# A change to a kernel

A Trainium2 kernel in raw Bass. Each change is traced through the code before it is run; then its result is given, and at the end why.

## The inputs

From the reference program:

~~~python
kernel_name = 'mk_xattn_ffn_d1_seqx_r4_8eb517'
~~~

The reference program's inputs, by name, type and shape:

~~~text
x: float32 [16, 256, 256]
ctx_1024: float32 [16, 256, 256]
L0_xattn_Wq1: float32 [256, 512]
L0_xattn_Wk1: float32 [256, 512]
L0_xattn_Wv1: float32 [256, 512]
L0_xattn_Wk2: float32 [256, 512]
L0_xattn_Wv2: float32 [256, 512]
L0_xattn_Wo: float32 [512, 256]
L0_xattn_bo: float32 [256]
L0_ffn_shared_w1: float32 [512, 256]
L0_ffn_shared_w2: float32 [256, 512]
L0_ffn_expert_w1: float32 [8, 512, 256]
L0_ffn_expert_w2: float32 [8, 256, 512]
L0_ffn_router_w: float32 [8, 256]
L0_ffn_ln_gamma: float32 [256]
L0_ffn_ln_beta: float32 [256]
~~~

## The kernel

This version passes the check below. Parts that the changes do not touch are left out, as marked.

~~~python
from contextlib import ExitStack
import concourse.bass as bass
from concourse import mybir
F32 = mybir.dt.float32
F16 = mybir.dt.float16
F32R = mybir.dt.float32r
I32 = mybir.dt.int32
U32 = mybir.dt.uint32
ALU = mybir.AluOpType
ACT = mybir.ActivationFunctionType
AX = mybir.AxisListType
P = 128
B, T, D = 16, 256, 256
HEADS, DH = 8, 64
INNER = HEADS * DH
KEYS = 2 * T
DC = D // P
IC = INNER // P
TB = T // P
KB = KEYS // P
UNITS = TB * HEADS
E, FW = 8, 512
FC = FW // P
EPS = 1e-5
QSCALE = DH ** -0.5
HSCALE = 16.0
RSCALE = 64.0
WSCALE = 64.0
TILES = B * TB
SLOTS = TILES + E - 1
RING = 8
OUTS = 4
ABSENT = 8192
FC_CTX, V2, FC_X, V3, Q0, Q1, K0, K1, K2, K3, V0, QUANT, V1 = range(13)
FRONT_AT = {0: FC_CTX, 2: V2, 3: FC_X, 5: V3, 6: Q0, 8: Q1, 9: K0, 10: K1, 11: K2, 12: K3, 13: V0, 14: QUANT, 15: V1}
FRONT = 13
SPLIT = 12
OT0, WO0, OT1, WO1, HT, UP0, UP1, DOWN = range(8)
TAIL_AT = {3: OT0, 4: WO0, 6: OT1, 7: WO1, 10: HT, 13: UP0, 14: UP1}
DOWN_AT = 2
TAIL = 8
HT_AT = next(u for u in TAIL_AT if TAIL_AT[u] == HT)
# ... lines 43 to 52 stand in the diff
def xattn_ffn(nc, x, ctx_in, wq1, wk1, wv1, wk2, wv2, wo, bo, sw1, sw2, ew1, ew2, router_w, gamma, beta, out):
    rows = nc.dram_tensor("rows", [B * T, 2 * D], F32, kind="Internal").ap()
    with ExitStack() as ctx:
        def sb(name, shape, dt):
            return ctx.enter_context(nc.sbuf_tensor(name, shape, dt))
        def bank(name):
            return ctx.enter_context(nc.psum_tensor(name, [P, 512], F32))
        def sem(name):
            return ctx.enter_context(nc.semaphore(name))
        ident = sb("ident", [P, P], F32)
# ... lines 63 to 66 left out
        minus_half = sb("minus_half", [P, TB], F32)
# ... lines 68 to 74 left out
        up_scale = sb("up_scale", [P, E + 1, FC], F32)
# ... lines 76 to 79 left out
        bo_row = sb("bo_row", [P, D], F32)
        rw_hi = sb("rw_hi", [P, DC, E], F16)
        rw_lo = sb("rw_lo", [P, DC, E], F16)
        x_in = sb("x_in", [P, TB, D], F32)
        c_in = sb("c_in", [P, TB, D], F32)
        x1 = sb("x1", [P, TB, D], F32)
        st1 = sb("st1", [P, TB, 6], F32)
        mv1 = sb("mv1", [P, TB, 2], F32)
        ve1 = sb("ve1", [P, TB], F32)
        rs1 = sb("rs1", [P, TB], F32)
        neg_mean1 = sb("neg_mean1", [P, TB], F32)
# ... lines 91 to 100 stand in the diff
        w_abs = sb("w_abs", [P, FC], F32)
# ... lines 102 to 111 stand in the diff
        ot_hi = sb("ot_hi", [P, IC, P], F16)
        ot_lo = sb("ot_lo", [P, IC, P], F16)
        xb = sb("xb", [P, TB, D], F32)
        x2 = sb("x2", [P, TB, D], F32)
        st2 = sb("st2", [P, TB, 6], F32)
        mv2 = sb("mv2", [P, TB, 2], F32)
        ve2 = sb("ve2", [P, TB], F32)
        rs2 = sb("rs2", [P, TB], F32)
        neg_mean2 = sb("neg_mean2", [P, TB], F32)
        shift2 = sb("shift2", [P, TB], F32)
        row = sb("row", [P, TB, 2 * D], F32)
        ht = sb("ht", [P, DC, T], F32)
        ht_hi = sb("ht_hi", [P, DC, T], F16)
        ht_lo = sb("ht_lo", [P, DC, T], F16)
        logits = sb("logits", [P, TILES, E], F32)
        th = sb("th", [P, 2, T], F32)
        gate = [sb(f"gate{i}", [P, 2, T], F32) for i in range(2)]
        g_hi = sb("g_hi", [P, FC, T], F16)
# ... lines 130 to 137 stand in the diff
        const_ready = sem("const_ready")
        weights_in = [sem(f"weights_in{i}") for i in range(6)]
# ... lines 140 to 145 left out
        prep_free = sem("prep_free")
        rw_hi_ready = sem("rw_hi_ready")
        diag_ready = sem("diag_ready")
        x_loaded = sem("x_loaded")
        c_loaded = sem("c_loaded")
        stats1 = sem("stats1")
        var1 = sem("var1")
        ve1_ready = sem("ve1_ready")
        rs1_ready = sem("rs1_ready")
        shift1_ready = sem("shift1_ready")
        x1_ready = sem("x1_ready")
# ... lines 157 to 164 stand in the diff
        scale_ready = sem("scale_ready")
        half_ready = sem("half_ready")
        half_up_ready = sem("half_up_ready")
        sign_ready = sem("sign_ready")
        tern_ready = sem("tern_ready")
        tern_moved = sem("tern_moved")
# ... lines 171 to 179 stand in the diff
        t_full = sem("t_full")
        route_full = sem("route_full")
# ... lines 182 to 185 left out
        xr_loaded = sem("xr_loaded")
        xb_ready = sem("xb_ready")
# ... lines 188 to 190 left out
        ve2_ready = sem("ve2_ready")
        rs2_ready = sem("rs2_ready")
        shift2_ready = sem("shift2_ready")
        hn_ready = sem("hn_ready")
        h_hi_ready = sem("h_hi_ready")
        h_lo_ready = sem("h_lo_ready")
        th_ready = sem("th_ready")
        gate_ready = sem("gate_ready")
        gated = sem("gated")
        g_hi_ready = sem("g_hi_ready")
        g_lo_ready = sem("g_lo_ready")
        shared_ready = sem("shared_ready")
        r_ready = sem("r_ready")
        rows_stored = sem("rows_stored")
# ... lines 205 to 232 left out
        def at_least(eng, s, value):
            if isinstance(value, int) and value <= 0:
                return
            eng.wait_ge(s, value)
# ... lines 237 to 251 left out
        def is_static(b):
            return isinstance(b, int)
        def has_front(b):
            return not is_static(b) or b + 1 < B
        def has_attention(b):
            return not is_static(b) or 0 <= b < B
        def has_tail(b):
            return not is_static(b) or 1 <= b <= B
        def has_down(b):
            return not is_static(b) or b >= 2
        def units_of(b):
            return range(UNITS)
        def matrix_of(f):
            return 1 if is_static(f) and f == 0 else f + 2
        def split_product(o, pairs):
            terms = [t for (lh, ll, rh, rl) in pairs for t in ((lh, rh), (lh, rl), (ll, rh))]
            for n, (l, r) in enumerate(terms):
                mm = nc.tensor.matmul(o, l, r, start=(n == 0), stop=(n == len(terms) - 1))
            return mm
        x_v = x.rearrange("b (t p) d -> b p t d", p=P)
        c_v = ctx_in.rearrange("b (t p) d -> b p t d", p=P)
        rows_v = rows.rearrange("(b t p) d -> b p t d", p=P, t=TB)
        ew1_v = ew1.rearrange("e (c p) d -> e p c d", p=P)
        ew2_v = ew2.rearrange("e (c p) f -> e p c f", p=P)
        raw_up = w_raw[:, :].rearrange("p (c d) -> p c d", c=FC)
        raw_down = w_raw[:, :].rearrange("p (c f) -> p c f", c=DC)
        fb2 = [a[:, :].rearrange("p (c t) -> p c t", c=2) for a in FB]
        fb_heads = [a[:, :].rearrange("p (h d) -> p h d", h=HEADS) for a in FB]
# ... lines 280 to 287 stand in the diff
            return ap.rearrange(form).bitcast(F32)
        map_columns = TILES * 2 * SLOTS
# ... lines 290 to 296 stand in the diff
            room[1] -= n
            return room[0][:, room[1]:room[1] + n]
        scale_terms = piece(SLOTS * FC * E).rearrange("p (c a e) -> p c a e", a=SLOTS, c=FC)
        score_e, hot, exps, incl, counts, place = (piece(TILES * E).rearrange("p (t e) -> p t e", e=E) for _ in range(6))
        steps32 = piece(E * TILES).rearrange("p (e t) -> p e t", e=E)
# ... lines 302 to 310 left out
        p_hi, p_lo = (piece(TILES // 2).bitcast(F16) for _ in range(2))
        iota_lane = x_in[:, 0, 0:P]
        iota_tile = x_in[:, 0, P:P + SLOTS]
        iota_tiles128 = x_in[:, 1, 0:TILES]
        iota_tile1 = x_in[:, 1, 32:32 + TILES]
# ... lines 316 to 329 stand in the diff
        g_rows = [g_ring[:, i, :] for i in range(RING)]
        iota_expert = iota_lane[:, 0:E]
        e_htf = [ht[:, :, 0:P], ht[:, :, P:2 * P]]
        e_hth = [ht_hi[:, :, 0:P], ht_hi[:, :, P:2 * P]]
        e_htl = [ht_lo[:, :, 0:P], ht_lo[:, :, P:2 * P]]
# ... lines 335 to 342 stand in the diff
        @block.sync
        def _(sp):
            sp.dma_start(c_in[:, :, :], c_v[0]).then_inc(c_loaded, 16)
            sp.dma_start(x_in[:, :, :], x_v[0]).then_inc(x_loaded, 16)
# ... lines 347 to 349 left out
            sp.dma_start(raw_up, sw1.rearrange("(c p) d -> p c d", p=P)).then_inc(raw_loaded, 16)
            sp.dma_start(landing[5].rearrange("p (c n) -> p c n", c=IC),
                         wo.rearrange("(c p) n -> p c n", p=P)).then_inc(weights_in[5], 16)
            sp.dma_start(rw_raw, router_w).then_inc(rw_in, 16)
            sp.dma_start(bo_raw, bo.rearrange("(a n) -> a n", a=1)).then_inc(bo_in, 16)
# ... lines 355 to 396 stand in the diff
            g = nc.gpsimd
            g.memset(ident[:, :], 0.0).then_inc(const_ready, 1)
# ... lines 399 to 402 left out
            g.memset(minus_half[:, :], -0.5).then_inc(const_ready, 1)
# ... lines 404 to 409 left out
            def number_lines():
                pool.wait_ge(x1_ready, B)
                g.iota(iota_lane, [[1, P]], base=0, channel_multiplier=0,
                       allow_small_or_imprecise_dtypes=True).then_inc(iota_ready, 1)
                g.iota(iota_tile, [[1, SLOTS]], base=0, channel_multiplier=0,
                       allow_small_or_imprecise_dtypes=True).then_inc(iota_ready, 1)
                g.iota(iota_tiles128, [[P, TILES]], base=0, channel_multiplier=0,
                       allow_small_or_imprecise_dtypes=True).then_inc(iota_ready, 1)
                g.iota(iota_tile1, [[1, TILES]], base=1, channel_multiplier=0,
                       allow_small_or_imprecise_dtypes=True).then_inc(iota_ready, 1)
                g.iota(iota_down, [[-1, E]], base=E, channel_multiplier=0,
                       allow_small_or_imprecise_dtypes=True).then_inc(iota_ready, 1)
                g.iota(iota_p, [[1, 1]], base=0, channel_multiplier=1,
                       allow_small_or_imprecise_dtypes=True).then_inc(iota_ready, 1)
# ... lines 424 to 474 stand in the diff
            pool.wait_ge(table_ready, 1)
            def gather(a):
                if a >= RING:
                    pool.wait_ge(e_out, a - RING + 1)
                g.indirect_dma_start(out=g_rows[a % RING], out_offset=None, in_=rows,
                                     in_offset=bass.IndirectOffsetOnAxis(ap=slot_idx[:, a:a + 1], axis=0),
                                     bounds_check=B * T - 1, oob_is_err=False).then_inc(gathered[a % RING], 16)
            for a in range(RING):
                gather(a)
            for a in range(SLOTS):
                pool.wait_ge(e_out, a + 1)
                g.indirect_dma_start(out=out, out_offset=bass.IndirectOffsetOnAxis(ap=slot_idx[:, a:a + 1], axis=0),
                                     in_=e_res[a % OUTS], in_offset=None,
                                     bounds_check=B * T - 1, oob_is_err=False).then_inc(stored[a % OUTS], 16)
                if a + RING < SLOTS:
                    gather(a + RING)
            for i in range(OUTS):
                pool.wait_ge(stored[i], 16 * len(range(i, SLOTS, OUTS)))
        @block.scalar
        def _(act):
            a_ = nc.scalar.activation
# ... lines 496 to 510 left out
            def prep_act(j):
                if j == SHARED_UP:
                    ternary_move((prep_full, j + 1), E, False, tb16, prep_free)
                elif j == ROUTER_W:
                    act.wait_ge(prep_full, j + 1)
                    tbr = TBK[:, 0:DC * E].rearrange("p (c e) -> p c e", c=DC)
                    a_(rw_hi[:, :, :], tbr, ACT.Copy, scale=RSCALE).then_inc(rw_hi_ready, 1)
                elif j == BIAS:
                    act.wait_ge(prep_full, j + 1)
                    a_(bo_row[:, :], TBK[:, 0:D], ACT.Copy).then_inc(prep_free, 1)
                elif j == SHARED_DOWN:
                    ternary_move((prep_full, j + 1), E, True, tb16, prep_free)
                else:
                    act.wait_ge(prep_full, j + 1)
                    a_(shared_row[:, :], TBK[:, 0:D], ACT.Copy).then_inc(prep_free, 1)
                    act.wait_ge(gb_in, 32)
                    act.wait_ge(half_up_ready, 1)
            def front_hi(b, par, e, j):
                f, fp = b + 1, 1 - par
                k = (j + fp) % 2
                if j == QUANT:
                    ternary_move((f_full, f * FRONT + QUANT + 1), e, fp == 1, fb16[k], tern_moved)
                    return
                act.wait_ge(f_full, f * FRONT + j + 1)
                if j in (FC_CTX, FC_X):
                    lo = T if j == FC_CTX else 0
                    a_(xt_hi[:, :, lo:lo + T], fb2[k], ACT.Copy).then_inc(f_hi, 1)
                elif j in (V0, V1, V2, V3):
# ... lines 539 to 553 stand in the diff
                last.then_inc(done, 1)
            def normalise_front(b):
                act.wait_ge(shift1_ready, b + 2)
                at_least(act, f_hi, (b + 1) * SPLIT)
                normalise([x1[:, 0, :], x1[:, 1, :]], x_in, rs1, shift1, x1_ready)
            def layernorm_tail(b):
                t = b - 1
                act.wait_ge(shift2_ready, t + 1)
                at_least(act, rows_stored, t * 16)
                normalise([row[:, 0, D:2 * D], row[:, 1, D:2 * D]], x2, rs2, shift2, hn_ready)
            def gate_hi(b, n):
                t = b - 1
                act.wait_ge(gated, t * 2 + n + 1)
                a_(g_hi[:, 2 * n:2 * n + 2, :], gate[n][:, :, :], ACT.Copy).then_inc(g_hi_ready, 1)
            def row_sums(n, down):
                cols, width = (DC, FW) if down else (FC, D)
                if is_static(n) and n < 3:
                    act.wait_ge(*((raw_by_pool, n * 16) if n else (raw_loaded, 16)))
                else:
                    act.wait_ge(raw_loaded, (n - 1) * 16)
# ... lines 574 to 578 left out
            def tail_act(b, j):
# ... lines 580 to 584 left out
                elif j == HT:
# ... lines 586 to 590 left out
                    a_(ht_hi[:, :, :], ht[:, :, :], ACT.Copy).then_inc(h_hi_ready, 1)
# ... lines 592 to 597 left out
            def body(b, par, e):
                for u in units_of(b):
                    g = b * UNITS + u
                    if is_static(b) and b == B and u == HT_AT + 3:
                        act.wait_ge(dve_step, 2)
                        a_(exps, exps, ACT.Exp, scale=1.0 / RSCALE).then_inc(exps_ready, 1)
# ... lines 604 to 611 left out
                    if is_static(b) and b == -1 and u < 6:
                        weight_hi(u)
# ... lines 614 to 630 stand in the diff
                        tail_act(b, TAIL_AT[u - 1])
                    if has_front(b) and u == SUMS_AT and not (is_static(b) and b <= 0):
                        row_sums(matrix_of(b + 1), par == 0)
                    if has_front(b) and u == NORM_X_AT:
# ... lines 635 to 675 left out
        def _(dve):
# ... lines 677 to 745 left out
            def stats_front(b):
                f = b + 1
                dve.wait_ge(x_loaded, (f + 1) * 16)
                for i in range(TB):
                    v.bn_stats(st1[:, i, :], x_in[:, i, :]).then_inc(stats1, 1)
            def variance_front(b):
# ... lines 752 to 756 left out
                v.tensor_scalar(ve1[:, :], mv1[:, :, 1], EPS, None, ALU.add).then_inc(ve1_ready, 1)
                v.tensor_scalar(neg_mean1[:, :], mv1[:, :, 0], -1.0, None, ALU.mult).then_inc(ve1_ready, 1)
            def front_lo(b, par, j):
                f, fp = b + 1, 1 - par
# ... lines 761 to 764 left out
                dve.wait_ge(f_hi, f * SPLIT + n + 1)
                if j in (FC_CTX, FC_X):
                    lo = T if j == FC_CTX else 0
                    v.tensor_tensor(xt_lo[:, :, lo:lo + T], fb2[k], xt_hi[:, :, lo:lo + T], ALU.subtract)\
                        .then_inc(f_lo, 1)
                elif j in (V0, V1, V2, V3):
                    jb = {V0: 0, V1: 1, V2: 2, V3: 3}[j]
                    v.scalar_tensor_tensor(v_st[fp][:, 1, jb, :, 0:DH], fb_heads[k], 1.0 / WSCALE,
# ... lines 773 to 784 stand in the diff
                v.reciprocal(inv_sum[:, :], sums[:, 4 * k:4 * k + 4]).then_inc(inv_ready, 1)
                dve.wait_ge(inv_ready, n + 1)
                dst = o_sb[:, k // 2, (k % 2) * 4 * DH:(k % 2 + 1) * 4 * DH].rearrange("p (h d) -> p h d", h=4)
                v.tensor_tensor(dst, o4[:, :, 0:DH], inv_sum[:, :].unsqueeze(2).broadcast_to([P, 4, DH]), ALU.mult)\
                    .then_inc(normed, 1)
# ... lines 790 to 794 left out
            def tail_dve(b, j):
                t = b - 1
                if j in (OT0, OT1):
                    dve.wait_ge(ot_hi_ready, t * 2 + (j == OT1) + 1)
                    v.tensor_tensor(ot_lo[:, :, :], TBK[:, :].rearrange("p (c t) -> p c t", c=IC),
                                    ot_hi[:, :, :], ALU.subtract).then_inc(ot_lo_ready, 1)
                elif j in (WO0, WO1):
                    i = int(j == WO1)
                    dve.wait_ge(t_full, t * TAIL + j + 1)
                    if i == 0:
                        dve.wait_ge(xb_ready, t + 1)
# ... lines 806 to 912 left out
            def body(b, par, e):
                for u in units_of(b):
# ... lines 915 to 919 left out
                    if is_static(b) and b == B and u == 14:
                        count_tokens()
                    if is_static(b) and b == B + 1 and u == 1:
# ... lines 923 to 930 stand in the diff
                        tail_dve(b - 1, DOWN)
                    if has_front(b) and u - 1 in FRONT_AT:
# ... lines 933 to 946 stand in the diff
                        if u == 1:
                            variance_front(b)
# ... lines 949 to 959 left out
            def split_lo(a, s):
                dve.wait_ge(e_ht_hi, a + 1)
                v.tensor_tensor(e_htl[s], e_htf[s], e_hth[s], ALU.subtract).then_inc(e_ht_lo, 1)
            def gate_up(a, s):
                dve.wait_ge(e_up_full, a + 1)
                sc = tile_scale[:, bass.ds(a, 1), :].rearrange("p a c -> p (a c)")
                v.tensor_tensor(e_up[s].rearrange("p (c t) -> p c t", c=FC),
                                PT[s][:, :].rearrange("p (c t) -> p c t", c=FC),
                                spread(sc, [P, FC, P], 2), ALU.mult).then_inc(e_u, 1)
# ... lines 969 to 1003 left out
        def _(pe):
# ... lines 1005 to 1029 left out
            def front_job(b, par, j):
# ... lines 1031 to 1041 left out
                if j in (FC_CTX, FC_X):
                    if j == FC_X:
                        pe.wait_ge(x1_ready, f + 1)
                    src = c_in if j == FC_CTX else x1
# ... lines 1046 to 1049 left out
                elif j in (V0, V1, V2, V3):
                    jb = {V0: 0, V1: 1, V2: 2, V3: 3}[j]
# ... lines 1052 to 1062 left out
                else:
                    cols = slice((j - K0) * P, (j - K0 + 1) * P)
                    for n, w in enumerate((WK1, WK2)):
                        last = split_product(fb2[k][:, n, :], [(w_hi[:, w, c, cols], w_lo[:, w, c, cols],
# ... lines 1067 to 1103 stand in the diff
                mm(S[0][:, 0:TILES * E], below16[:, :], hot16, start=True, stop=True)
                mm(S[1][:, 0:TILES * E], ones16[:, :], hot16, start=True, stop=True).then_inc(ranks_ready, 1)
            def route(src):
                for i in range(TB):
                    tok = slice(i * P, (i + 1) * P)
# ... lines 1109 to 1112 left out
            def tail_job(b, j):
# ... lines 1114 to 1119 left out
                if j in (OT0, OT1):
                    i = int(j == OT1)
                    pe.wait_ge(normed, t * 4 + 2 * i + 2)
# ... lines 1123 to 1141 left out
                elif j in (UP0, UP1):
                    if j == UP0:
                        pe.wait_ge(h_lo_ready, t + 1)
# ... lines 1145 to 1150 left out
                else:
                    pe.wait_ge(g_lo_ready, t * 2 + 2)
                    for i in range(TB):
                        tok = slice(i * P, (i + 1) * P)
                        for c in range(FC):
# ... lines 1156 to 1180 stand in the diff
                        tail_job(b - 1, DOWN)
                    if is_static(b) and b == B and u == HT_AT + 1:
                        pe.wait_ge(h_lo_ready, B)
                        route(FB[0]).then_inc(route_full, 1)
                    if is_static(b) and b == B and u == 13:
                        ranks()
                    if is_static(b) and b <= 0 and u in PREP_AT[b]:
# ... lines 1188 to 1195 stand in the diff
                for i in range(TILES):
                    last = mm(TBK[:, n * 2 * SLOTS:(n + 1) * 2 * SLOTS].rearrange("p (g a) -> p g a", g=2),
                              lane_hot[:, i, :], m[:, i, :, :], start=(i == 0), stop=(i == TILES - 1))
# ... lines 1199 to 1258 left out
~~~

## The check

Each version is built for the chip and then run in the instruction-level simulator with its race detector on. The run must end, and the outputs must be finite and agree with the reference within bounds. A version can fail by a data race, a semaphore race, a deadlock, NaN or inf, wrong values, a read of memory that it has not written, or a refusal by the build. The simulator fills memory that was never written with NaN and refuses most reads of bytes that still belong to an earlier tile.

## Change 1, to the kernel above

~~~diff
--- before.py
+++ after.py
@@ -43,10 +43,15 @@
 LATE = (99,)
 NORM_X_AT = 2
 NORM_H_AT = 9
-GATE_HI_AT = {14: 0}
+GATE_HI_AT = {15: 0}
 SUMS_AT = 1
 QUANTISE_AT = {4: 0, 7: 1, 10: 2}
 SHARED_Q = 2
+NU = B * UNITS
+LAG = 4
+PT_RING = 6
+PROBS_RING = 3
+HL_RING = 4
 ROUTER_W, BIAS, SHARED_UP, SHARED_DOWN, SHARED_ROW = range(5)
 PREP_AT = {-1: {6: ROUTER_W, 7: BIAS, 8: SHARED_UP}, 0: {4: SHARED_DOWN, 6: SHARED_ROW}}
 PREP = 5
@@ -91,10 +96,8 @@
         shift1 = sb("shift1", [P, TB], F32)
         xt_hi = sb("xt_hi", [P, DC, KEYS], F16)
         xt_lo = sb("xt_lo", [P, DC, KEYS], F16)
-        q_stage = [sb(f"q_stage{i}", [P, 2, 2, T], F16) for i in range(2)]
-        k_stage = [sb(f"k_stage{i}", [P, 2, KEYS], F16) for i in range(3)]
-        q_st = [sb(f"q_st{i}", [P, HEADS, 2, T], F16) for i in range(2)]
-        k_st = [sb(f"k_st{i}", [P, HEADS, KEYS], F16) for i in range(2)]
+        q_st = sb("q_st", [P, 2, 2, IC, T], F16)
+        k_st = [sb(f"k_st{i}", [P, 2, IC, KEYS], F16) for i in range(2)]
         v_st = [sb(f"v_st{i}", [P, 2, KB, HEADS, DH], F16) for i in range(2)]
         pause = sb("pause", [P, 1], F32)
         w_raw = sb("w_raw", [P, 1024], F32)
@@ -102,10 +105,10 @@
         w_half = sb("w_half", [P, 2, FC], F32)
         above = sb("above", [P, 1024], F16)
         under = sb("under", [P, 1024], F16)
-        probs = [sb(f"probs{i}", [P, KEYS], F32) for i in range(2)]
+        probs = [sb(f"probs{i}", [P, KEYS], F32) for i in range(PROBS_RING)]
         neg_max = sb("neg_max", [P, 4], F32)
-        pt_hi = [sb(f"pt_hi{i}", [P, KB, P], F16) for i in range(2)]
-        pt_lo = [sb(f"pt_lo{i}", [P, KB, P], F16) for i in range(2)]
+        p_split = [sb(f"p_split{i}", [P, 2, KEYS], F16) for i in range(HL_RING)]
+        pt = sb("pt", [P, PT_RING, 2 * KB, P], F16)
         sums = sb("sums", [P, UNITS], F32)
         inv_sum = sb("inv_sum", [P, 4], F32)
         o_sb = sb("o_sb", [P, TB, INNER], F32)
@@ -130,8 +133,8 @@
         g_lo = sb("g_lo", [P, FC, T], F16)
         rw_raw = gate[0][0:E, 0, :]
         bo_raw = gate[1][0:1, 0, :]
-        S = [bank("S0"), bank("S1")]
-        PT = [bank("PT0"), bank("PT1")]
+        S = [bank(f"S{i}") for i in range(4)]
+        PT = S[2:4]
         O = bank("O")
         FB = [bank("FB0"), bank("FB1")]
         TBK = bank("TBK")
@@ -157,8 +160,6 @@
         f_full = sem("f_full")
         f_hi = sem("f_hi")
         f_lo = sem("f_lo")
-        q_stacked = [sem("q_stacked0"), sem("q_stacked1")]
-        k_stacked = [sem(f"k_stacked{i}") for i in range(IC)]
         raw_loaded = sem("raw_loaded")
         raw_by_pool = sem("raw_by_pool")
         abs_ready = sem("abs_ready")
@@ -171,9 +172,9 @@
         scores_ready = sem("scores_ready")
         max_ready = sem("max_ready")
         probs_ready = sem("probs_ready")
-        pt_ready = sem("pt_ready")
-        pt_hi_ready = sem("pt_hi_ready")
-        pt_lo_ready = sem("pt_lo_ready")
+        p_hi_ready = sem("p_hi_ready")
+        p_lo_ready = sem("p_lo_ready")
+        pt_in = [sem(f"pt_in{i}") for i in range(PT_RING)]
         pv_done = sem("pv_done")
         inv_ready = sem("inv_ready")
         normed = sem("normed")
@@ -280,8 +281,8 @@
         fb16 = [a[:, :].bitcast(F16) for a in FB]
         tb16 = TBK[:, :].bitcast(F16)
         tb2 = TBK[:, :].rearrange("p (c t) -> p c t", c=2)
-        landing = [k_st[0][:, 0:4, :], k_st[0][:, 4:8, :], k_st[1][:, 0:4, :], k_st[1][:, 4:8, :],
-                   q_st[1][:, 0:4, :, :].rearrange("p h a t -> p h (a t)"), q_st[1][:, 4:8, :, :].rearrange("p h a t -> p h (a t)")]
+        landing = [k_st[0][:, 0, :, :], k_st[0][:, 1, :, :], k_st[1][:, 0, :, :], k_st[1][:, 1, :, :],
+                   v_st[1][:, 0, :, :, :].rearrange("p k h d -> p k (h d)"), v_st[1][:, 1, :, :, :].rearrange("p k h d -> p k (h d)")]
         landing = [a.rearrange("p a b -> p (a b)").bitcast(F32) for a in landing]
         diag = row[:, 0, 0:2 * P].rearrange("p (c t) -> p c t", c=DC)
         def as_floats(ap, form):
@@ -290,7 +291,7 @@
         spare = [as_floats(v_st[1][:, :, :, :, :], "p a b h t -> p (a b h t)"),
                  as_floats(v_st[0][:, :, :, :, :], "p a b h t -> p (a b h t)")[:, map_columns // 2:],
                  above[:, :].bitcast(F32), under[:, :].bitcast(F32)]
-        spare += [as_floats(a[:, :, :, :], "p c k t -> p (c k t)") for a in q_stage]
+        spare += [as_floats(a[:, :, :], "p a k -> p (a k)") for a in p_split[0:2]]
         spare = [[a, a.shape[1]] for a in spare]
         def piece(n):
             room = next(a for a in spare if a[1] >= n)
@@ -316,14 +317,14 @@
         iota_down = x_in[:, 1, 64:64 + E]
         iota_p = x_in[:, 1, 96:97]
         ones32 = x_in[:, 1, 128:128 + TILES]
-        lane_hot = q_st[0][:, :, :, :].rearrange("p a h t -> p (a h t)").rearrange("p (t l) -> p t l", l=P)
+        lane_hot = pt[:, 0:4, :, :].rearrange("p r k t -> p (r k) t")
         tile_hot = w_raw[:, :].bitcast(F16)[:, 0:TILES * SLOTS].rearrange("p (t a) -> p t a", a=SLOTS)
-        map_ids = q_st[1][:, :, :, :].rearrange("p a h t -> p (a h t)")[:, 0:TILES * 2 * SLOTS]\
+        map_ids = q_st[:, :, :, :, :].rearrange("p i a c t -> p (i a c t)")[:, 0:TILES * 2 * SLOTS]\
             .rearrange("p (t g a) -> p t g a", g=2, a=SLOTS)
         map_probs = v_st[0][:, :, :, :, :].rearrange("p a b h t -> p (a b h t)")[:, 0:TILES * 2 * SLOTS]\
             .rearrange("p (t g a) -> p t g a", g=2, a=SLOTS)
-        diag_all = k_st[1][:, :, :].rearrange("p a b -> p (a b)").bitcast(F32)
-        row_scales = k_st[0][:, :, :].rearrange("p a b -> p (a b)").bitcast(F32)\
+        diag_all = k_st[1][:, :, :, :].rearrange("p a b c -> p (a b c)").bitcast(F32)
+        row_scales = k_st[0][:, :, :, :].rearrange("p a b c -> p (a b c)").bitcast(F32)\
             .rearrange("p (e d) -> p e d", e=E)
         g_ring = w_split[:, :, :, :, :].rearrange("p a n c m -> p (a n c m)").bitcast(F32)[:, 0:RING * 2 * D]\
             .rearrange("p (r d) -> p r d", r=RING)
@@ -335,8 +336,8 @@
         e_up = [x1[:, 0:2, :].rearrange("p a b -> p (a b)"), x2[:, 0:2, :].rearrange("p a b -> p (a b)")]
         e_tanh = [xb[:, :, :].rearrange("p a b -> p (a b)"), c_in[:, :, :].rearrange("p a b -> p (a b)")]
         e_gate = [o_sb[:, 0, :], o_sb[:, 1, :]]
-        e_gh = [k_stage[0][:, 0, :], k_stage[0][:, 1, :]]
-        e_gl = [k_stage[1][:, 0, :], k_stage[1][:, 1, :]]
+        e_gh = [pt[:, 4, 0:4, :].rearrange("p k t -> p (k t)"), pt[:, 4, 4:8, :].rearrange("p k t -> p (k t)")]
+        e_gl = [pt[:, 5, 0:4, :].rearrange("p k t -> p (k t)"), pt[:, 5, 4:8, :].rearrange("p k t -> p (k t)")]
         e_yv = [w_raw[:, 0:D], w_raw[:, D:2 * D]]
         OE = [O[:, 0:D], FB[1][:, 0:D]]
         e_res = [row[:, i // 2, (i % 2) * D:(i % 2 + 1) * D] for i in range(OUTS)]
@@ -355,42 +356,39 @@
             sp.dma_start(gb[:, 0, :], gamma.rearrange("(c p) -> p c", p=P), allow_slow_non_contiguous=True).then_inc(gb_in, 16)
             sp.dma_start(gb[:, 1, :], beta.rearrange("(c p) -> p c", p=P), allow_slow_non_contiguous=True).then_inc(gb_in, 16)
             sp.dma_start(xb[:, :, :], x_v[0]).then_inc(xr_loaded, 16)
+            def raw_load(f):
+                sp.wait_ge(tern_ready, f + SHARED_Q)
+                e, down = f // 2, f % 2 == 1
+                sp.dma_start(raw_down if down else raw_up, (ew2_v if down else ew1_v)[e]).then_inc(raw_loaded, 16)
+            def turn_probs(g):
+                sp.wait_ge(p_lo_ready, g + 1)
+                if g >= PT_RING:
+                    sp.wait_ge(pv_done, g - PT_RING + 1)
+                sp.dma_start(pt[:, g % PT_RING, :, :], p_split[g % HL_RING][:, :, :].rearrange("p a k -> p (a k)"),
+                             transpose=True).then_inc(pt_in[g % PT_RING], 16)
             def body(b, par, e):
                 f, t, fp = b + 1, b - 1, 1 - par
-                if has_front(b) and not (is_static(b) and b == -1):
-                    at_least(sp, tern_ready, f + SHARED_Q)
-                    src = (ew1_v if fp == 0 else ew2_v)[bass.ds(e, 1)].rearrange("e p c d -> p (e c) d")
-                    sp.dma_start(raw_up if fp == 0 else raw_down, src).then_inc(raw_loaded, 16)
-                if has_front(b):
-                    if not is_static(b) or f + 1 < B:
-                        nb = bass.ds(f + 1, 1)
-                        sp.wait_ge(f_full, f * FRONT + FC_CTX + 1)
-                        sp.dma_start(c_in[:, :, :], c_v[nb].rearrange("b p t d -> p (b t) d")).then_inc(c_loaded, 16)
-                        sp.wait_ge(x1_ready, f + 1)
-                        sp.dma_start(x_in[:, :, :], x_v[nb].rearrange("b p t d -> p (b t) d")).then_inc(x_loaded, 16)
-                if has_down(b):
-                    sp.wait_ge(r_ready, b - 1)
-                    sp.dma_start(rows_v[bass.ds(b - 2, 1)].rearrange("b p t d -> p (b t) d"), row[:, :, :])\
-                        .then_inc(rows_stored, 16)
-                if has_front(b):
-                    for s in range(2):
-                        sp.wait_ge(f_lo, f * SPLIT + Q0 + s + 1)
-                        for odd in range(2):
-                            for half in range(2):
-                                sp.dma_start(q_st[fp][half * DH:(half + 1) * DH, 4 * s + odd:4 * s + odd + 3:2, :, :],
-                                             q_stage[s][odd * DH:(odd + 1) * DH, :, :, :]).then_inc(q_stacked[s], 16)
-                    for c in range(IC):
-                        sp.wait_ge(f_lo, f * SPLIT + K0 + c + 1)
-                        for odd in range(2):
-                            for half in range(2):
-                                sp.dma_start(k_st[fp][half * DH:(half + 1) * DH, 2 * c + odd, :],
-                                             k_stage[c % 3][odd * DH:(odd + 1) * DH, half, :])\
-                                    .then_inc(k_stacked[c], 16)
-                if has_tail(b):
-                    if not is_static(b) or t + 1 < B:
+                for u in units_of(b):
+                    g = b * UNITS + u
+                    if b == 0 and u == 4:
+                        raw_load(1)
+                    if u == 13 and 2 <= b + 2 < B:
+                        raw_load(b + 2)
+                    if has_front(b) and f + 1 < B:
+                        if u == 2:
+                            sp.wait_ge(f_full, f * FRONT + FC_CTX + 1)
+                            sp.dma_start(c_in[:, :, :], c_v[f + 1]).then_inc(c_loaded, 16)
+                        if u == 4:
+                            sp.wait_ge(x1_ready, f + 1)
+                            sp.dma_start(x_in[:, :, :], x_v[f + 1]).then_inc(x_loaded, 16)
+                    if has_down(b) and u == 5:
+                        sp.wait_ge(r_ready, b - 1)
+                        sp.dma_start(rows_v[b - 2], row[:, :, :]).then_inc(rows_stored, 16)
+                    if has_tail(b) and t + 1 < B and u == 9:
                         sp.wait_ge(x2_ready, t * 2 + 2)
-                        sp.dma_start(xb[:, :, :], x_v[bass.ds(t + 1, 1)].rearrange("b p t d -> p (b t) d"))\
-                            .then_inc(xr_loaded, 16)
+                        sp.dma_start(xb[:, :, :], x_v[t + 1]).then_inc(xr_loaded, 16)
+                    if 0 <= g - 1 < NU:
+                        turn_probs(g - 1)
             slots(sp, body)
         @block.gpsimd
         def _(pool):
@@ -424,51 +422,65 @@
                 g.memset(ones32, 1.0).then_inc(iota_ready, 1)
                 pool.wait_ge(f_lo, B * SPLIT)
                 g.memset(g_ring, 0.0).then_inc(zeroed, 1)
+            def ternary(n):
+                pool.wait_ge(sign_ready, n * 2 + 2)
+                g.tensor_tensor(above[:, :], above[:, :], under[:, :], ALU.subtract).then_inc(tern_ready, 1)
+            def split_probs(n):
+                pool.wait_ge(p_hi_ready, n + 1)
+                g.tensor_tensor(p_split[n % HL_RING][:, 1, :], probs[n % PROBS_RING][:, :], p_split[n % HL_RING][:, 0, :],
+                                ALU.subtract).then_inc(p_lo_ready, 1)
+            def gate_scale(t, j):
+                pool.wait_ge(gate_ready, t * 2 + j + 1)
+                sc = up_scale[:, E, 2 * j:2 * j + 2].unsqueeze(2).broadcast_to([P, 2, T])
+                g.tensor_tensor(gate[j][:, :, :], gate[j][:, :, :], sc, ALU.mult).then_inc(gated, 1)
+            def gate_rest(t, j):
+                pool.wait_ge(g_hi_ready, t * 2 + j + 1)
+                g.tensor_tensor(g_lo[:, 2 * j:2 * j + 2, :], gate[j][:, :, :], g_hi[:, 2 * j:2 * j + 2, :],
+                                ALU.subtract).then_inc(g_lo_ready, 1)
             def body(b, par, e):
                 f, t, fp = b + 1, b - 1, 1 - par
-                if has_front(b):
-                    pool.wait_ge(ve1_ready, f * 2 + 2)
-                    g.tensor_tensor(rs1[:, :], ve1[:, :], minus_half[:, :], ALU.pow).then_inc(rs1_ready, 1)
-                    pool.wait_ge(rs1_ready, f + 1)
-                    g.tensor_tensor(shift1[:, :], neg_mean1[:, :], rs1[:, :], ALU.mult).then_inc(shift1_ready, 1)
-                def ternary():
-                    n = matrix_of(f)
-                    pool.wait_ge(sign_ready, n * 2 + 2)
-                    g.tensor_tensor(above[:, :], above[:, :], under[:, :], ALU.subtract).then_inc(tern_ready, 1)
-                if is_static(b) and b == -1:
-                    pool.wait_ge(tern_ready, 1)
-                    g.dma_start(out=raw_up, in_=ew1_v[0]).then_inc(raw_by_pool, 16)
-                if has_front(b) and not has_tail(b):
-                    ternary()
-                if is_static(b) and b == -1:
-                    pool.wait_ge(tern_ready, 2)
-                    g.dma_start(out=raw_down, in_=sw2.rearrange("(c p) f -> p c f", p=P)).then_inc(raw_by_pool, 16)
-                if has_down(b):
-                    pool.wait_ge(shared_ready, b - 1)
-                    g.tensor_tensor(row[:, :, 0:D], row[:, :, 0:D], x2[:, :, :], ALU.add).then_inc(r_ready, 1)
-                if is_static(b) and b == B:
-                    number_lines()
-                if has_tail(b):
-                    pool.wait_ge(xr_loaded, (t + 1) * 16)
-                    if is_static(b) and b == 1:
-                        pool.wait_ge(prep_free, PREP)
-                    g.tensor_tensor(xb[:, :, :], xb[:, :, :], bo_row[:, :].unsqueeze(1).broadcast_to([P, TB, D]),
-                                    ALU.add).then_inc(xb_ready, 1)
-                    pool.wait_ge(ve2_ready, t * 2 + 2)
-                    g.tensor_tensor(rs2[:, :], ve2[:, :], minus_half[:, :], ALU.pow).then_inc(rs2_ready, 1)
-                    pool.wait_ge(rs2_ready, t + 1)
-                    g.tensor_tensor(shift2[:, :], neg_mean2[:, :], rs2[:, :], ALU.mult).then_inc(shift2_ready, 1)
-                    pool.wait_ge(h_hi_ready, t + 1)
-                    g.tensor_tensor(ht_lo[:, :, :], ht[:, :, :], ht_hi[:, :, :], ALU.subtract).then_inc(h_lo_ready, 1)
-                    if has_front(b):
-                        ternary()
-                    for j in range(2):
-                        pool.wait_ge(gate_ready, t * 2 + j + 1)
-                        sc = up_scale[:, E, 2 * j:2 * j + 2].unsqueeze(2).broadcast_to([P, 2, T])
-                        g.tensor_tensor(gate[j][:, :, :], gate[j][:, :, :], sc, ALU.mult).then_inc(gated, 1)
-                        pool.wait_ge(g_hi_ready, t * 2 + j + 1)
-                        g.tensor_tensor(g_lo[:, 2 * j:2 * j + 2, :], gate[j][:, :, :], g_hi[:, 2 * j:2 * j + 2, :],
-                                        ALU.subtract).then_inc(g_lo_ready, 1)
+                for u in units_of(b):
+                    n = b * UNITS + u
+                    if has_down(b) and u < 2:
+                        gate_rest(b - 2, u)
+                    if has_front(b) and u == 2:
+                        pool.wait_ge(ve1_ready, f * 2 + 2)
+                        g.tensor_tensor(rs1[:, :], ve1[:, :], minus_half[:, :], ALU.pow).then_inc(rs1_ready, 1)
+                        pool.wait_ge(rs1_ready, f + 1)
+                        g.tensor_tensor(shift1[:, :], neg_mean1[:, :], rs1[:, :], ALU.mult).then_inc(shift1_ready, 1)
+                    if b == -1 and u == 3:
+                        pool.wait_ge(tern_ready, 1)
+                        g.dma_start(out=raw_up, in_=ew1_v[0]).then_inc(raw_by_pool, 16)
+                        ternary(1)
+                        pool.wait_ge(tern_ready, 2)
+                        g.dma_start(out=raw_down, in_=sw2.rearrange("(c p) f -> p c f", p=P)).then_inc(raw_by_pool, 16)
+                    if has_tail(b) and u == 3:
+                        pool.wait_ge(xr_loaded, (t + 1) * 16)
+                        if b == 1:
+                            pool.wait_ge(prep_free, PREP)
+                        g.tensor_tensor(xb[:, :, :], xb[:, :, :], bo_row[:, :].unsqueeze(1).broadcast_to([P, TB, D]),
+                                        ALU.add).then_inc(xb_ready, 1)
+                    if has_down(b) and u == 4:
+                        pool.wait_ge(shared_ready, b - 1)
+                        g.tensor_tensor(row[:, :, 0:D], row[:, :, 0:D], x2[:, :, :], ALU.add).then_inc(r_ready, 1)
+                    if b == B and u == 5:
+                        number_lines()
+                    if has_tail(b) and u == 9:
+                        pool.wait_ge(ve2_ready, t * 2 + 2)
+                        g.tensor_tensor(rs2[:, :], ve2[:, :], minus_half[:, :], ALU.pow).then_inc(rs2_ready, 1)
+                        pool.wait_ge(rs2_ready, t + 1)
+                        g.tensor_tensor(shift2[:, :], neg_mean2[:, :], rs2[:, :], ALU.mult).then_inc(shift2_ready, 1)
+                    if has_front(b) and b >= 1 and u == 11:
+                        ternary(matrix_of(f))
+                    if has_tail(b) and u == 12:
+                        pool.wait_ge(h_hi_ready, t + 1)
+                        g.tensor_tensor(ht_lo[:, :, :], ht[:, :, :], ht_hi[:, :, :], ALU.subtract).then_inc(h_lo_ready, 1)
+                    if b == 0 and u == 13:
+                        ternary(matrix_of(f))
+                    if has_tail(b) and u >= 14:
+                        gate_scale(t, u - 14)
+                    if 0 <= n - 1 < NU:
+                        split_probs(n - 1)
             slots(pool, body)
             pool.wait_ge(rows_stored, 16 * B)
             pool.wait_ge(zeroed, 1)
@@ -539,15 +551,10 @@
                     jb = {V0: 0, V1: 1, V2: 2, V3: 3}[j]
                     a_(v_st[fp][:, 0, jb, :, 0:DH], fb_heads[k], ACT.Copy, scale=1.0 / WSCALE).then_inc(f_hi, 1)
                 elif j in (Q0, Q1):
-                    at_least(act, q_stacked[j - Q0], f * 64)
-                    a_(q_stage[j - Q0][:, :, 0, :], fb2[k], ACT.Copy, scale=1.0 / WSCALE).then_inc(f_hi, 1)
+                    s = 2 * (j - Q0)
+                    a_(q_st[:, fp, 0, s:s + 2, :], fb2[k], ACT.Copy, scale=1.0 / WSCALE).then_inc(f_hi, 1)
                 else:
-                    c = j - K0
-                    if c == 3:
-                        act.wait_ge(k_stacked[0], f * 64 + 64)
-                    else:
-                        at_least(act, k_stacked[3 if c == 0 else c], f * 64)
-                    a_(k_stage[c % 3][:, 0, :], FB[k][:, :], ACT.Copy, scale=1.0 / WSCALE).then_inc(f_hi, 1)
+                    a_(k_st[fp][:, 0, j - K0, :], FB[k][:, :], ACT.Copy, scale=1.0 / WSCALE).then_inc(f_hi, 1)
             def normalise(dst, src, rs, shift, done):
                 for i in range(TB):
                     last = a_(dst[i], src[:, i, :], ACT.Identity, bias=shift[:, i:i + 1], scale=rs[:, i:i + 1])
@@ -614,17 +621,11 @@
                     if is_static(b) and b <= 0:
                         for n in {(-1, 5): (0,), (-1, 10): (1,), (0, 1): (2,), (0, 6): (3,)}.get((b, u), ()):
                             row_sums(n, n > 1)
-                    if (has_attention(b) and not (is_static(b) and b == 0 and u == 0)) or (is_static(b) and b == B and u == 0):
-                        act.wait_ge(pt_ready, g)
-                        if not (is_static(b) and b == 0 and u < 3):
-                            act.wait_ge(pv_done, g - 2)
-                        a_(pt_hi[(u + 1) % 2][:, :, :], PT[(u + 1) % 2][:, :].rearrange("p (k i) -> p k i", k=KB),
-                           ACT.Copy).then_inc(pt_hi_ready, 1)
                     if has_attention(b):
                         act.wait_ge(max_ready, g + 1)
-                        if not (is_static(b) and b == 0 and u < 2):
-                            act.wait_ge(pt_ready, g - 1)
-                        a_(probs[u % 2][:, :], S[u % 2][:, :], ACT.Exp, bias=neg_max[:, u % 4:u % 4 + 1],
+                        if g >= PROBS_RING:
+                            act.wait_ge(p_lo_ready, g - PROBS_RING + 1)
+                        a_(probs[g % PROBS_RING][:, :], S[u % 4][:, :], ACT.Exp, bias=neg_max[:, u % 4:u % 4 + 1],
                            accum_out=sums[:, u:u + 1])\
                             .then_inc(probs_ready, 1)
                     if has_tail(b) and TAIL_AT.get(u - 1) in LATE:
@@ -773,12 +774,18 @@
                                            v_st[fp][:, 0, jb, :, 0:DH], ALU.mult, ALU.subtract).then_inc(f_lo, 1)
                 elif j in (Q0, Q1):
                     s = j - Q0
-                    v.scalar_tensor_tensor(q_stage[s][:, :, 1, :], fb2[k], 1.0 / WSCALE, q_stage[s][:, :, 0, :],
+                    v.scalar_tensor_tensor(q_st[:, fp, 1, 2 * s:2 * s + 2, :], fb2[k], 1.0 / WSCALE,
+                                           q_st[:, fp, 0, 2 * s:2 * s + 2, :], ALU.mult, ALU.subtract).then_inc(f_lo, 1)
+                else:
+                    c = j - K0
+                    v.scalar_tensor_tensor(k_st[fp][:, 1, c, :], FB[k][:, :], 1.0 / WSCALE, k_st[fp][:, 0, c, :],
                                            ALU.mult, ALU.subtract).then_inc(f_lo, 1)
-                else:
-                    s = (j - K0) % 3
-                    v.scalar_tensor_tensor(k_stage[s][:, 1, :], FB[k][:, :], 1.0 / WSCALE, k_stage[s][:, 0, :],
-                                           ALU.mult, ALU.subtract).then_inc(f_lo, 1)
+            def round_probs(g):
+                dve.wait_ge(probs_ready, g + 1)
+                if g >= HL_RING:
+                    old = g - HL_RING
+                    dve.wait_ge(pt_in[old % PT_RING], 16 * (old // PT_RING + 1))
+                v.tensor_copy(p_split[g % HL_RING][:, 0, :], probs[g % PROBS_RING][:, :]).then_inc(p_hi_ready, 1)
             def normalise_heads(n, k):
                 o4 = O[:, (k % 2) * 4 * DH:(k % 2 + 1) * 4 * DH].rearrange("p (h d) -> p h d", h=4)
                 dve.wait_ge(pv_done, (n + 1) * 4)
@@ -923,8 +930,13 @@
                         place_tokens()
                     if has_attention(b):
                         dve.wait_ge(scores_ready, g + 1)
-                        v.tensor_reduce(neg_max[:, u % 4:u % 4 + 1], S[u % 2][:, :], AX.X, ALU.max, negate=True)\
+                        v.tensor_reduce(neg_max[:, u % 4:u % 4 + 1], S[u % 4][:, :], AX.X, ALU.max, negate=True)\
                             .then_inc(max_ready, 1)
+                    group = b * 4 + u // 4 - 2
+                    if u % 4 == 0 and 0 <= group < 4 * B:
+                        normalise_heads(group, group % 4)
+                    if 0 <= g - 1 < NU:
+                        round_probs(g - 1)
                     if has_tail(b) and TAIL_AT.get(u - 1, LATE[0]) not in LATE:
                         tail_dve(b, TAIL_AT[u - 1])
                     if has_down(b) and u == DOWN_AT + 1:
@@ -933,14 +945,6 @@
                         front_lo(b, par, FRONT_AT[u - 1])
                     if has_attention(b) and u == 0:
                         front_lo(b - 1, 1 - par, V1)
-                    if (has_attention(b) and not (is_static(b) and b == 0 and u == 0)) or (is_static(b) and b == B and u == 0):
-                        s = (u + 1) % 2
-                        dve.wait_ge(pt_hi_ready, g)
-                        v.tensor_tensor(pt_lo[s][:, :, :], PT[s][:, :].rearrange("p (k i) -> p k i", k=KB),
-                                        pt_hi[s][:, :, :], ALU.subtract).then_inc(pt_lo_ready, 1)
-                    if u % 4 == 1 and ((has_attention(b) and not (is_static(b) and b == 0 and u == 1)) or
-                                       (is_static(b) and b == B and u == 1)):
-                        normalise_heads(b * 4 + u // 4 - 1, (u // 4 - 1) % 4)
                     if has_front(b):
                         if u == 0:
                             stats_front(b)
@@ -1067,37 +1071,34 @@
                                                                 xt_hi[:, c, n * T:(n + 1) * T], xt_lo[:, c, n * T:(n + 1) * T])
                                                             for c in range(DC)])
                 last.then_inc(f_full, 1)
-            def scores(b, par, u):
-                g = b * UNITS + u
-                ib, h = u // HEADS, u % HEADS
+            def scores(g):
+                b, u = g // UNITS, g % UNITS
+                par, c, ib = b % 2, (u // 2) % IC, u // HEADS
+                if ib == 0:
+                    pe.wait_ge(f_lo, b * SPLIT + K0 + c + 1)
+                if g >= 4:
+                    pe.wait_ge(probs_ready, g - 2)
+                tok = slice(ib * P, (ib + 1) * P)
+                for n, (ql, kl) in enumerate(((0, 0), (0, 1), (1, 0))):
+                    for odd in range(2):
+                        rows_ = slice(odd * DH, (odd + 1) * DH)
+                        last = mm(S[(u + odd) % 4][:, :], q_st[rows_, par, ql, c, tok], k_st[par][rows_, kl, c, :],
+                                  start=(n == 0), stop=(n == 2))
+                        if n == 2:
+                            last.then_inc(scores_ready, 1)
+            def weigh_values(g):
+                u, par = g % UNITS, (g // UNITS) % 2
+                h, r = u % HEADS, g % PT_RING
                 if u == 0:
-                    for s in range(2):
-                        pe.wait_ge(q_stacked[s], (b + 1) * 64)
-                    for c in range(IC):
-                        pe.wait_ge(k_stacked[c], (b + 1) * 64)
-                if not (is_static(b) and b == 0 and u < 2):
-                    pe.wait_ge(probs_ready, g - 1)
-                for k in range(2):
-                    last = mm(S[u % 2][:, :], q_st[par][:, h, k, ib * P:(ib + 1) * P], k_st[par][:, h, :],
-                              start=(k == 0), stop=(k == 1))
-                last.then_inc(scores_ready, 1)
-            def transpose_probs(g, s, ring):
-                pe.wait_ge(probs_ready, g + 1)
-                if ring:
-                    pe.wait_ge(pt_lo_ready, g - 1)
-                for k in range(KB):
-                    last = nc.tensor.transpose(PT[s][:, k * P:(k + 1) * P], probs[s][:, k * P:(k + 1) * P], ident[:, :])
-                last.then_inc(pt_ready, 1)
-            def weigh_values(g, u, par, group, ring):
-                h = u % HEADS
-                if u % 4 == 0 and ring:
-                    pe.wait_ge(normed, group)
-                pe.wait_ge(pt_lo_ready, g + 1)
+                    pe.wait_ge(f_lo, (g // UNITS + 1) * SPLIT)
+                if u % 4 == 0 and g >= 4:
+                    pe.wait_ge(normed, g // 4)
+                pe.wait_ge(pt_in[r], 16 * (g // PT_RING + 1))
                 o1 = O[:, h * DH:(h + 1) * DH]
                 for jb in range(KB):
-                    mm(o1, pt_hi[u % 2][:, jb, :], v_st[par][:, 0, jb, h, :], start=(jb == 0), stop=False)
-                    mm(o1, pt_hi[u % 2][:, jb, :], v_st[par][:, 1, jb, h, :], start=False, stop=False)
-                    last = mm(o1, pt_lo[u % 2][:, jb, :], v_st[par][:, 0, jb, h, :], start=False, stop=(jb == KB - 1))
+                    mm(o1, pt[:, r, jb, :], v_st[par][:, 0, jb, h, :], start=(jb == 0), stop=False)
+                    mm(o1, pt[:, r, jb, :], v_st[par][:, 1, jb, h, :], start=False, stop=False)
+                    last = mm(o1, pt[:, r, KB + jb, :], v_st[par][:, 0, jb, h, :], start=False, stop=(jb == KB - 1))
                 last.then_inc(pv_done, 1)
             def ranks():
                 pe.wait_ge(onehot_ready, 1)
@@ -1156,25 +1157,13 @@
                             mm(tb2[:, i, :], g_hi[:, c, tok], down16[:, E, c, :], start=(c == 0), stop=False)
                             last = mm(tb2[:, i, :], g_lo[:, c, tok], down16[:, E, c, :], start=False, stop=(c == FC - 1))
                 last.then_inc(t_full, 1)
-            def values(b, par, u):
-                last = is_static(b) and b == B
-                if (has_attention(b) and not (is_static(b) and b == 0 and u < 2)) or (last and u < 2):
-                    g, pu = b * UNITS + u, (u - 2) % UNITS
-                    pp = par if u >= 2 else 1 - par
-                    weigh_values(g - 2, pu, pp, b * 4 + (u - 2) // 4, not (is_static(b) and g - 2 < 4))
             def body(b, par, e):
-                last_slot = is_static(b) and b == B
                 for u in units_of(b):
                     g = b * UNITS + u
-                    if (has_attention(b) and not (is_static(b) and b == 0 and u == 0)) or (last_slot and u == 0):
-                        transpose_probs(g - 1, (u + 1) % 2, not (is_static(b) and g - 1 < 2))
-                    late = u % 4 == 2
-                    if not late:
-                        values(b, par, u)
-                    if u + 1 < UNITS and has_attention(b):
-                        scores(b, par, u + 1)
-                    elif u + 1 == UNITS and (not is_static(b) or b + 1 < B):
-                        scores(b + 1, 1 - par, 0)
+                    if u % 2 == 0 and 0 <= g + 2 < NU:
+                        scores(g + 2)
+                    if u % 4 and 0 <= g - LAG < NU:
+                        weigh_values(g - LAG)
                     if has_tail(b) and u in TAIL_AT:
                         tail_job(b, TAIL_AT[u])
                     if has_down(b) and u == DOWN_AT:
@@ -1188,8 +1177,8 @@
                         prep_job(PREP_AT[b][u])
                     if has_front(b) and u in FRONT_AT:
                         front_job(b, par, FRONT_AT[u])
-                    if late:
-                        values(b, par, u)
+                    if u % 4 == 0 and 0 <= g - LAG < NU:
+                        weigh_values(g - LAG)
             slots(pe, body)
             pe.wait_ge(maps_ready, 4)
             for n, m in enumerate((map_ids, map_probs)):
~~~

### Trace

1. Hunks in order.
 - Constants: GATE_HI_AT becomes {15: 0}; NU=256, LAG=4, PT_RING=6, PROBS_RING=3, HL_RING=4.
 - Buffers: q_stage and k_stage go. q_st becomes [P,2,2,IC,T], k_st [P,2,IC,KEYS], probs 3 slots, p_split 4 slots, pt [P,6,8,128].
 - PSUM: S has 4 banks, PT = S[2:4].
 - Semaphores: q_stacked, k_stacked, pt_ready and pt_hi/lo_ready go; p_hi_ready, p_lo_ready and pt_in[6] come.
 - sync: per-unit body, raw_load, and turn_probs by DMA transpose.
 - gpsimd: per-unit body, with split_probs and ternary.
 - scalar: Q/K go directly into q_st/k_st; exp goes to probs[g % 3] from S[u % 4].
 - vector: Q/K low parts, round_probs, and normalise_heads moved to u % 4 == 0.
 - tensor: scores(g) does two heads, weigh_values(g-LAG) reads pt; its place in the unit changes.

2. Size. PSUM holds S 4, O 1, FB 2, TBK 1 = 8 banks of 2 KiB, exactly full. Removed per partition: q_stage 4 KiB, k_stage 6, q_st 16, k_st 16, probs 4, pt_hi/lo 4 = 50 KiB. Added: q_st 8, k_st 16, probs 6, p_split 8, pt 12 = 50 KiB. Growth is zero.

3. Are the views the right length? k_st[0][:,0] is 4*512 f16 = 1024 floats, as a landing needs. v_st[1][:,0] is 4*8*64 = 2048 f16, also 1024 floats. Each p_split is 1024 f16 = 512 floats, the size of the old q_stage. lane_hot is 4*8 = 32 rows of 128, equal to TILES. map_ids takes 32*2*39 = 2496 of 4096. All fit.

4. Scores. Head 2c+odd lies on partitions odd*64.., and `scores` reads `q_st[rows_, par, ql, c, tok]` against the same rows of k_st. The terms are hi*hi, hi*lo and lo*hi, as in `split_product`; lo*lo is left out. The two row tiles write different banks, S[u%4] and S[(u+1)%4], so the PSUM page's row-tile hazard does not arise. scores(0) runs at b=-1, u=14 and waits f_lo >= 7; K0 was issued at u=9. For g=4, `probs_ready, g - 2` = 2 covers heads 0 and 1, whose banks are rewritten. At g=254 it is 252, covering heads 250 and 251. Every bank is free.

5. Could neg_max's four columns be overwritten early? The reduce for head g follows scores(g), or scores(g-1) when g is odd, which needs exp of g-3 or g-4. Column g%4 was last read by exp g-4, so it is closed.

6. The probability ring. exp(g) waits p_lo_ready g-2, which covers head g-3 in the three-slot ring. round_probs(g) waits for the transpose of g-4, whose count is 16*(old//6+1): for g=4, pt_in[0] >= 16; for g=255, old=251, slot 5, 16*42 = 672. turn_probs(g) waits pv_done g-5 before rewriting its pt slot. Each slot has its own semaphore, and its next DMA follows the PE wait for the previous one. The DMA page restricts transposes to HWDGE, 2-byte data and SBUF destination, and warns of two transposing streams; only sync issues them here, in F16.

7. Is there a deadlock? PE step g weighs g-4, needing pt_in of g-4; vector rounds g-4 at its step g-3 and sync turns it. At u%4==0, vector waits pv_done through head g-5, weighed at PE step g-1, before PE's late weigh(g-4) waits normed. scores(g+2) needs exp g-1, which needs p_lo g-3. Each wait points to earlier work. raw_load(2) at b=0, u=13 needs tern_ready 4, supplied by gpsimd's ternary(3) at u=13. No cycle shows.

8. q_st and k_st reuse. Batch f=b+1 writes parity f%2, last read by batch b-1. That batch's last scores(16b-2) is issued at block b-1, u=12. Q0's f_full comes at block b, u=6, later on PE, and matmuls complete in order. Closed by f_full.

9. Same question for v_st, whose reader has been delayed. The old body weighed head g-2, so batch b-1's last head ran at block b, u=1. FRONT_AT is `2: V2`, so the V2 job at u=2 followed it and its f_full covered the read. Now `weigh_values(g - LAG)` has lag 4. By hand at b=1: u=0 weighs head 12 (late), u=1 head 13, u=2 head 14 and then front_job V2 for f=2, u=3 head 15. Head 15 is weighed after V2 has signalled.

10. Do they share a buffer? For f=2, fp = 0. Scalar runs `a_(v_st[fp][:, 0, jb, :, 0:DH], fb_heads[k], ACT.Copy, ...)` with jb=2, all heads of v_st[0]. weigh_values(15) has par = 0, h = 7, and reads `v_st[par][:, 0, jb, h, :]` for jb 0..3, so v_st[0][:,0,2,7,:] is both read and written. Vector's low write to v_st[0][:,1,2] overlaps the jb=2 low read in the same way.

11. Does some other wait order the scalar write after head 15's matmuls? In front_hi the only wait is `act.wait_ge(f_full, f * FRONT + j + 1)`, = 2*13+2 = 28, incremented by PE at u=2 before weigh_values(15). Chains through exp at g up to 18 give p_lo up to 16, then p_hi, then pt_in of head 13, then pv_done 8; 16 would be needed. max_ready leads to scores(18) at PE u=0, also earlier. normalise_front goes through rs1/shift1 to vector's u=1, with pv_done 12 at most. Vector's normalise_heads before u=4 waits pv_done 12 only (group 2 at u=0); the wait for 16 is at u=4, after front_lo(V2) at u=3. Lines 604 to 611 of the scalar body are left out, but the vector's visible V2 call is at u=3 and PE's next front job FC_X comes at u=3. Nothing printed closes this.

12. Is it reachable in time? weigh_values(15) waits pt_in[3] >= 48, a transpose DMA with about 2 µs fixed cost by the DMA page, while scalar may write as soon as V2 is in FB. It recurs for every b from 1 to 14. V3 at u=5 and the others follow head 15 and are safe.

13. Remaining places. p_split and pt reuse in the routing phase follows vector's pv_done 256 wait at b=16, u=4. landing[5] in v_st[1] is first overwritten in block 0, after weight_hi at b=-1 on the same engine; the low split's lines are left out.

14. Weighing: rings, counts and size hold. The one unclosed access is the V2 write into v_st[fp] against head 15's value matmuls, unordered on every schedule from block 1. Wrong values could follow, but the race detector is expected to report the missing order first.

Verdict before the run: it fails with a data race (chance of passing: 8 in 100).

### Result

The version failed with a data race.

~~~text
RaceCondition: Single-core race (core 0)
WRITE(v_st0) without proper synchronization with prior op READ(v_st0) which is PE instruction #509, but this WRITE is only synchronized with PE instructions through #500.
Prior Instruction I-8984 :  PE Matmult out=[dt.float32@O_set+448:[[512, 128], [1, 64]]] in=[dt.float16@v_st0_set+1472:[[4096, 128], [1, 64]], dt.float16@pt_set+3840:[[6144, 128], [1, 128]]] start_tensor_calc=False stop_tensor_calc=False tile_size=(128, 128) tile_position=(0, 0) 
Current Instruction I-2389 : ACT Activation wait:S[f_full]>=28 out=[dt.float16@v_st0_set+1024:[[4096, 128], [1, 512]]] in=[dt.float32@FB1_set:[[512, 128], [1, 512]], 0, 0.015625, 0] func=ActivationFunctionType.Copy  update:S[f_hi]++1
~~~

## Trying a fix

Steps 9 to 11 found it: O_set+448 is head 7 and pt_set+3840 is slot 3, so PE #509 is head 15's low term for jb=2; Activation's V2 write holds only f_full>=28. Its write needs pv_done through the preceding batch; Vector's follows through f_hi.

~~~diff
--- before.py
+++ after.py
@@ -550,4 +550,5 @@
                 elif j in (V0, V1, V2, V3):
                     jb = {V0: 0, V1: 1, V2: 2, V3: 3}[j]
+                    at_least(act, pv_done, b * UNITS)
                     a_(v_st[fp][:, 0, jb, :, 0:DH], fb_heads[k], ACT.Copy, scale=1.0 / WSCALE).then_inc(f_hi, 1)
                 elif j in (Q0, Q1):
~~~

At b=1 the wait is pv_done >= 16, which includes head 15; at b=-1 and b=0 `at_least` emits nothing. V1's call passes its own b, so its count fits too. The new risk is a deadlock: PE weighs head 15 first at u=3, needing only exp, round, split and transpose from earlier scalar steps, so no cycle appears. No space is added. A fault in the moved routing aliases could still have been hidden. Chance of passing: 80 in 100.

The patched version passed the check.

The run confirms that the added `pv_done` wait orders the pair and builds no deadlock; the patched version was not run on a chip. It is a cure: the program itself now holds V2's write back, giving up its overlap with head 15's matmuls. For V3, V0 and V1 the same wait is already met. "V1's call passes its own b" guesses at scalar lines left out; only the vector's call is printed. The deadlock argument rests on left-out lines too: where scalar writes V2, and some of what PE's earlier jobs of the block wait for. Those jobs come before head 15 in PE's order, so "needing only exp, round, split and transpose" is too short a list; the run, not the argument, shows that they end. Issuing V2 after that head in PE's body would also serve.

## Why change 1 failed

The rule is the overview page's, in the Trainium skill: engines run in parallel, and unsynchronised access to the same memory is a real hazard. In the kernel before the change, the value matmuls trailed by two heads, so batch b-1's last head was weighed at unit 1, ahead of the V2 job at unit 2. PE's issue order made `f_full` cover that read. The change also takes out scalar's `act.wait_ge(pv_done, g - 2)`, which at unit 2 of block b asked for 16b and so for that same head; scalar's V2 call is left out, but if it stands at unit 3, as the vector's does, this wait covered the read as well. A chip could mix batch 2's values into batch 0's last head; no chip run shows it.

The trace in hindsight. The forecast before the first run was right, and steps 9 to 11 decided it: the lag, the buffer parity and the missing wait. The message bears their conclusion out.

Step 11 has a false chain: "pt_in of head 13, then pv_done 8". `p_lo_ready` 16 covers head 15, whose rounding waits for the transpose of head 15-4 = 11, and that transpose waits `pv_done` 11-6+1 = 6. The strongest of these chains is still 12, from `normalise_heads`; the write's own `f_full` wait covers head 14, which makes 15, so 16 is not reached.

Step 11 also leaned on unprinted scalar lines 604 to 611; the message shows the write's own wait and that nothing else ordered it. Step 13 left the low split of the weights open; the patched version's pass reported no fault there. Step 13 also names the wrong engine: `landing[5]` is `v_st[1][:, 1]`, which the vector's `front_lo` overwrites, not scalar; that write is ordered after scalar's `weight_hi` by the `f_hi` wait.

To carry over. When a software pipeline's lag is lengthened, recheck each buffer that the delayed stage reads: find its last delayed read and the waits that the overwriting engine holds before its write, and see that at least one of them is still ordered after that read. A wait that held through one engine's issue order counts only if the delayed read still comes before the increment in that order; one that the change removed no longer counts.
